# A change to a kernel

A Trainium2 kernel in raw Bass. Each change is traced through the code before it is run; then its result is given, and at the end why.

## The inputs

The reference program's inputs, by name, type and shape:

~~~text
L0_attn_x: float32 [8, 512, 256]
L0_attn_qw: float32 [256, 256]
L0_attn_qb: float32 [256]
L0_attn_kw: float32 [256, 256]
L0_attn_vw: float32 [256, 256]
L0_attn_vb: float32 [256]
L0_attn_ow: float32 [256, 256]
L0_attn_ob: float32 [256]
L0_attn_lna_w: float32 [256]
L0_attn_lnb_w: float32 [256]
L0_attn_lnc_w: float32 [16]
L0_attn_lnd_w: float32 [16]
L0_attn_lqw: float32 [16, 16]
L0_attn_lqb: float32 [16]
L0_attn_lkw: float32 [16, 16]
L0_attn_lkb: float32 [16]
L0_attn_lvw: float32 [16, 16]
L0_attn_lvb: float32 [16]
L0_ffn_router_weight: float32 [32, 256]
L0_ffn_router_bias: float32 [32]
L0_ffn_gate_w: float32 [32, 128, 256]
L0_ffn_up_w: float32 [32, 128, 256]
L0_ffn_down_w: float32 [32, 256, 128]
L0_ffn_shared_gate_w: float32 [256, 256]
L0_ffn_shared_up_w: float32 [256, 256]
L0_ffn_shared_down_w: float32 [256, 256]
~~~

## The kernel

This version passes the check below. Parts that the changes do not touch are left out, as marked.

~~~python
import itertools
from contextlib import ExitStack
import numpy as np
import concourse.bass as bass
from concourse import mybir
F32 = mybir.dt.float32
BF16 = mybir.dt.bfloat16
I32 = mybir.dt.int32
U16 = mybir.dt.uint16
U32 = mybir.dt.uint32
ALU = mybir.AluOpType
ACT = mybir.ActivationFunctionType
AX = mybir.AxisListType
P = 128
BATCH, CTX, D = 8, 512, 256
HEADS, HD = 16, 16
ROWS = 16
TOKENS = BATCH * CTX
TT = TOKENS // P
REST = (CTX - ROWS) // ROWS
E, I, TOPK = 32, 128, 4
GROUPS, GSIZE, TOPG = 4, 8, 2
PAIRS = TOKENS * TOPK
# ... lines 24 to 28 left out
ROUTE_SCALE = 2.5
CAP = TOKENS + P
SPARE = E * CAP
CAP_TILES = CAP // P
USED_MOST = (PAIRS + E * (P - 1)) // P
# ... lines 34 to 41 stand in the diff
FIXED = 137
PART = 11
LATER = [(a, a + PART) for a in range(FIXED, USED_MOST, PART)]
assert LATER[-1][1] == USED_MOST
MOVES = 4
RING = MOVES * TOPK
NARROW = 26
def place_of(u):
    return u % (RING // 2) if u < RING + RING // 2 else u % RING
def before_in_place(u):
    return [v for v in range(max(u - RING, 0), u) if place_of(v) == place_of(u)][-1:]
# ... lines 53 to 56 left out
MOVED = [[n for n in range(TT - 1) if move_of(n) == m] for m in range(MOVES)]
ROW = D + 1
PITCH = D + 16
EARLY = 32
assert EARLY <= (PARTS[1][1] - 1) * TOPK - E * (P - 1) // P
# ... lines 62 to 70 stand in the diff
ADD_IN_LOOP = {3: 13, 6: 14, 7: 15}
ATT_STEPS = 4 + 6 * ITERATIONS - 1 + 2
LOGIT_STEPS = [4 + 6 * it + 2 for it in range(ITERATIONS)]
ROOTS = [1, 1, *GROUPS_OF_TILES[0:4]]
LAST_KEYS = 4 + 6 * (ITERATIONS - 1) + 3
SHARED = TT // 2
# ... lines 77 to 181 left out
def build_program(nc, x, qkvo, gate_up, down, sh_gate_up, sh_down, router, rows, cols, local, out,
                  tokens_dram, pairs_dram):
    ctx = ExitStack()
    with ctx:
        def sb(name, shape, dt=F32):
            return ctx.enter_context(nc.sbuf_tensor(name, shape, dt))
        def sem(name):
            return ctx.enter_context(nc.semaphore(name))
        two_banks = [ctx.enter_context(nc.psum_tensor(f"two_banks{i}", [P, 2, 512], F32)) for i in range(4)]
        bank = [two_banks[i // 2][:, i % 2, :] for i in range(8)]
# ... lines 192 to 195 left out
        x_sb = sb("x_sb", [P, TT, D])
# ... lines 197 to 207 left out
        prefix = [by_expert(sum(spans), k) for k in range(len(PARTS))]
# ... lines 209 to 221 left out
        wts = sb("wts", [P, TT, TOPK])
        slot_i = sb("slot_i", [P, TT * TOPK], I32)
        pause = sb("pause", [P, TT * TOPK], BF16)
        pair_ids = sb("pair_ids", [P, TT * TOPK], I32)
        used = sb("used", [1, 4], I32)
        tables = sb("tables", [1, 2, TABLE], I32)
        chunk = sb("chunk", [P, 3, E + 1])
        blank_at = sb("blank_at", [1, E], I32)
        first_slot = sb("first_slot", [P, E])
# ... lines 231 to 236 left out
        work = routing[:, 4 * TT * E:].rearrange("p (m n) -> p m n", m=3)
        def piece(k, n=1):
            return scratch[:, k * TT * E:(k + n) * TT * E]
        sc3 = piece(0).rearrange("p (t e) -> p t e", e=E)
        sel = piece(1)
        hot_0 = piece(2)[:, 0:E // 2].bitcast(BF16)
        tmp3 = work[:, 0, :].rearrange("p (t e) -> p t e", e=E)
        def att(k, n=1):
            return scratch[:, 2 * TT * E + TT * E // 2 + k * D:2 * TT * E + TT * E // 2 + (k + n) * D]
        work_flat = work[:, :, :].rearrange("p m n -> p (m n)")
        def att_w(k, n=1):
            return work_flat[:, k * D:(k + n) * D]
# ... lines 249 to 255 stand in the diff
        iota_g = sb("iota_g", [P, GROUPS])
        iota_u = sb("iota_u", [P, 2])
        ecol = sb("ecol", [P, 8])
        loopb = sb("loopb", [P, 26 * D])
        def lb(k, n=1):
            return loopb[:, k * D:(k + n) * D]
        xg = lb(0, 17)[:, 0:RING * PITCH].rearrange("p (r d) -> p r d", d=PITCH)
        more = work[:, 1:3, :].rearrange("p a n -> p (a n)")
        yb = [more[:, k * D:(k + 1) * D] for k in range(OUTS)]
# ... lines 265 to 270 stand in the diff
        xnT_0 = att(2).rearrange("p (c t) -> p c t", c=KC)
        pair_hid_0 = lb(18).rearrange("p (m t) -> p m t", m=2)
        xg_last = lb(19, 5)[:, 0:TOPK * PITCH].rearrange("p (r d) -> p r d", d=PITCH)
        pair_hid = lb(19, 4).rearrange("p (m t) -> p m t", m=2)
        table_out = sb("table_out", [P, 16])
# ... lines 276 to 280 left out
        batch_mask = sb("batch_mask", [P, 2, ROWS])
        spread = att_mem_b[:, 0:4 * P].rearrange("p (g a t) -> p g a t", g=4, a=4)
        local_sb = sb("local_sb", [P, 3, HD])
        blockw = lb(23, 3).rearrange("p (m h d) -> p m h d", m=6, d=HD)[:, 0:3]
        ones_f = lb(23, 3)[:, 4 * P:5 * P]
        at_a, at_b, at_c = att(0), att(1), att(2)
        staged_w = sb("staged_w", [P, 2, KC, 2 * I])
        at_d = staged_w[:, 0, 0, :]
        inT = att(3, 2).rearrange("p (m c t) -> p m c t", m=2, c=KC)
        at_T = att(5).rearrange("p (c t) -> p c t", c=KC)
        late_work = att(5)[:, 0:3 * E].rearrange("p (m n) -> p m n", m=3)
# ... lines 292 to 299 left out
        stop_i = sb("stop_i", [P, 1], I32)
# ... lines 301 to 334 left out
        moved = [sem(f"moved{r}") for r in range(RING)]
# ... lines 336 to 339 left out
        xg_in = [sem(f"xg_in{r}") for r in range(RING)]
        scattered = [sem(f"scattered{k}") for k in range(OUTS)]
# ... lines 342 to 345 left out
        hid_ready = sem("hid_ready")
# ... lines 347 to 349 left out
        gate_done = sem("gate_done")
        up_done = sem("up_done")
        pair_silu_done = sem("pair_silu_done")
        pair_hid_ready = sem("pair_hid_ready")
        pair_y_done = sem("pair_y_done")
# ... lines 355 to 360 stand in the diff
        stored = sem("stored")
        turn_ps = [bank[0][:, 0:D].rearrange("p (c t) -> p c t", c=KC),
                   bank[1][:, 0:D].rearrange("p (c t) -> p c t", c=KC)]
        diff_ps = bank[1][:, D:D + 1]
        early_turn_ps = [bank[0 if n % 2 == 0 and n < LATE_TURNS else 7][:, 0:D].rearrange("p (c t) -> p c t", c=KC)
                         for n in range(TT)]
        logit_ps = [bank[4], bank[5]]
        late_logit_ps = bank[7][:, D:2 * D]
        rank_ps = [bank[1][:, 0:8 * E], bank[1][:, 8 * E:16 * E], bank[1][:, 0:15 * E], bank[5][:, D:D + E]]
# ... lines 370 to 375 stand in the diff
        gate_ps, up_ps = bank[2], bank[3]
        pair_y_ps = bank[6].rearrange("p (i d) -> p i d", i=2)
        logit_0_ps = bank[7][:, D:D + E]
        gate_0_ps, up_0_ps = bank[4][:, 0:D], bank[4][:, D:2 * D]
        pair_y_0_ps = bank[5][:, 0:D]
        def y_ps(u):
            return bank[6 + u % 2][:, 0:D]
        x_rest = x[:, ROWS:CTX, :].rearrange("b (q j) d -> q b (j d)", j=REST)
        out_rest = out[:, ROWS:CTX, :].rearrange("b (q j) d -> q b (j d)", j=REST)
        pair_tiles = pairs_dram.rearrange("(p t k) d -> p t (k d)", t=TT, k=TOPK)
# ... lines 386 to 388 left out
        def _(sp):
            sp.dma_start(x_sb[:, 0, :], x[:, 0:ROWS, :]).then_inc(att_x_in, 16)
            sp.dma_start(row_sb[:, 0:FIRST_ROWS], rows[:, 0:FIRST_ROWS].to_broadcast([P, FIRST_ROWS])).then_inc(ob_in, 16)
            for g, (a, b) in enumerate(GROUPS_OF_TILES):
                sp.dma_start(x_sb[:, a:b, :].rearrange("p j d -> p (j d)"),
# ... lines 394 to 396 left out
                elif g == 2:
                    sp.dma_start(row_sb[:, FIRST_ROWS:], rows[:, FIRST_ROWS:].to_broadcast([P, ROW_LEN - FIRST_ROWS])
                                 ).then_inc(small_in, 16)
                elif g == 3:
# ... lines 401 to 409 left out
            sp.wait_ge(slots_ready, len(PARTS))
# ... lines 411 to 414 left out
            sp.wait_ge(pair_added, 10)
# ... lines 416 to 418 left out
            sp.wait_ge(up_done, SHARED - 2)
            sp.wait_ge(pair_added, KEPT_IN_XNT)
            sp.dma_start(gu_w[:, 26:E - 2], gate_up[:, 26:E - 2]).then_inc(gu_in[1], 16)
            sp.wait_ge(up_done, SHARED)
# ... lines 423 to 427 left out
            def make_blank(e):
                if e == 0:
                    sp.wait_ge(blanks_known, 1)
                first = e // EIDS * EIDS
                if first not in blanks_at:
                    _, blanks_at[first] = nc.values_load_multi_w_load_instructions(
                        blank_at[0:1, first:first + EIDS], engines=(mybir.EngineType.SP,), min_val=0, max_val=SPARE - P,
                        skip_runtime_bounds_check_because="a slot of an expert that is followed by P or more rows of its own")
                sp.dma_start(slots_dram[bass.ds(blanks_at[first][e % EIDS], P), :], blank[:, :]).then_inc(blanked, 16)
            rows_at = {}
            def load_row(u):
                first = u // EIDS * EIDS
                if first not in rows_at:
                    _, rows_at[first] = nc.values_load_multi_w_load_instructions(
                        tables[0:1, 1, first:first + EIDS], engines=(mybir.EngineType.SP,), min_val=0,
                        max_val=SPARE, skip_runtime_bounds_check_because="clamped to the spare rows where the table is made")
                return rows_at[first][u % EIDS]
            def load_tile(u):
                r = place_of(u)
                for v in before_in_place(u):
                    sp.wait_ge(x_turned, v + 1)
                    sp.wait_ge(scattered[v % OUTS], 16 * (v // OUTS + 1))
# ... lines 450 to 455 stand in the diff
                for k in range(TOPK):
                    sp.wait_ge(moved[move_of(n) * TOPK + k], 16 * (MOVED[move_of(n)].index(n) + 1))
            for u in range(FIXED):
# ... lines 459 to 470 stand in the diff
                    load_tile(u)
            slots = sp.value_load(used[0:1, 0:1], min_val=0, max_val=USED_MOST)
            used_parts(sp, slots, part)
# ... lines 474 to 497 stand in the diff
            made = [0]
            def const(ins):
                made[0] += 1
                ins.then_inc(consts_made, 1)
# ... lines 502 to 514 left out
            const(pool.memset(ones_b[:, :], 1.0))
            for mask, n, width in ((head_mask, HEADS // 2, HD), (quad_mask, 4, 32)):
                const(pool.memset(mask[:, :], 1.0))
                const(pool.affine_select(mask[:, :], mask[:, :], [[-width, n]], ALU.is_ge, 0.0, base=0,
                                         channel_multiplier=1))
                const(pool.affine_select(mask[:, :], mask[:, :], [[width, n]], ALU.is_ge, 0.0, base=width - 1,
# ... lines 521 to 523 left out
            pool.iota(blank[:, D:ROW].bitcast(I32), [[0, 1]], base=PAIRS, channel_multiplier=0).then_inc(blank_made, 1)
# ... lines 525 to 527 left out
            for g in range(4):
                q = batch_mask[32 * g:32 * g + 32]
                const(pool.affine_select(q[:, 0, :], q[:, 0, :], [[0, ROWS]], ALU.is_ge, MASKED, base=ROWS - 1,
                                         channel_multiplier=-1))
                const(pool.affine_select(q[:, 1, :], q[:, 1, :], [[0, ROWS]], ALU.is_ge, MASKED, base=-ROWS,
# ... lines 533 to 551 left out
            def move(n):
                t = (n + 1) % TT
                if t == 0:
                    pool.wait_ge(slots_ready, len(PARTS) + 1)
                else:
                    pool.wait_ge(slots_ready, 1 + [a <= t < b for a, b in PARTS].index(True))
                pool.wait_ge(staged, 2 * n + 2)
                if n >= NARROW:
                    for k in range(TOPK):
                        pool.wait_ge(moved[move_of(n - MOVES) * TOPK + k], 16 * (MOVED[move_of(n - MOVES)].index(n - MOVES) + 1))
# ... lines 562 to 569 left out
            def scatter(u):
                pool.wait_ge(y_ready, u + 1)
                pool.indirect_dma_start(out=pairs_dram,
# ... lines 573 to 575 left out
                                        oob_is_err=False).then_inc(scattered[u % OUTS], 16)
# ... lines 577 to 584 left out
            def part(a, b):
                for u in range(a, b):
                    scatter(u)
                for k in range(OUTS):
                    pool.wait_ge(scattered[k], 16 * len(range(k, b, OUTS)))
# ... lines 590 to 592 left out
        def _(act):
# ... lines 594 to 619 left out
            def stage(n):
# ... lines 621 to 625 left out
                if n < TT - 1:
                    for k in range(TOPK):
                        wait_if(act, moved[r + k], 16 * MOVED[move_of(n)].index(n))
                else:
                    act.wait_ge(pair_y_done, SHARED)
                act.activation(rows_of[:, :, 0:D], x_sb[:, t, :].unsqueeze(1).to_broadcast([P, TOPK, D]),
                               ACT.Identity, bias=shift[:, t:t + 1], scale=rstd[:, t:t + 1]).then_inc(staged, 1)
                act.activation(rows_of[:, :, D:ROW].rearrange("p r a -> p (r a)").bitcast(I32),
                               pair_ids[:, t * TOPK:(t + 1) * TOPK], ACT.Copy).then_inc(staged, 1)
            def work(step):
                for kind, j in fill(FILL_ACT, step):
# ... lines 637 to 647 left out
                    elif kind == "C":
# ... lines 649 to 652 left out
                        else:
                            act.wait_ge(logits_done, b - 1 if j < len(PARTS) else TT)
# ... lines 655 to 669 left out
                    elif kind == "E":
                        load_table(ACT.Exp)
                        act.wait_ge(att_exp, 2 * j + 1)
                        act.activation(prob, prob, ACT.Exp, scale=float(HD) ** -0.5).then_inc(att_exp, 1)
# ... lines 674 to 692 left out
            def gate(u):
                act.wait_ge(gu_done, u + 1)
                wait_if(act, hid_ready, u - 1)
                act.activation(silu[:, u % 2, 0:I], bank[2 + u % 2][:, 0:I], ACT.Silu).then_inc(silu_done, 1)
            def keep_y(u):
                act.wait_ge(y_done, u + 1)
                wait_if(act, scattered[u % OUTS], 16 * (u // OUTS))
                act.activation(yb[u % OUTS], y_ps(u), ACT.Copy).then_inc(y_ready, 1)
            def part(a, b):
                keep_x(a)
                keep_x(a + 1)
                for u in range(a, b):
# ... lines 705 to 711 left out
                    if u == SHARE_STEP:
                        act.wait_ge(gate_done, SHARED + 1)
# ... lines 714 to 721 left out
        def _(pe):
            pe.wait_ge(consts_made, 4)
            turned = [0]
            def turn(n):
# ... lines 726 to 730 left out
                elif n >= 2:
# ... lines 732 to 736 left out
            def logits(n, o):
                pe.wait_ge(xnT_ready, n + 1)
                for c in range(KC):
                    ins = pe.matmul(o, xnT[:, n, c, :] if n < TT - 1 else xnT_0[:, c, :], rt_w[:, c, :], start=(c == 0), stop=(c == KC - 1),
                                    skip_group_check=True)
                ins.then_inc(logits_done, 1)
            def logits_of_tile(n):
# ... lines 744 to 752 left out
                part, at = [(k, n + 1 - a) for k, (a, b) in enumerate(PARTS) if a <= n + 1 < b][0]
                logits(n, logit_ps[part][:, at * E:(at + 1) * E])
            def rank(part):
                pe.wait_ge(hot_ready, part + 1)
                if part < len(PARTS):
                    a, b = PARTS[part]
                    pe.matmul(rank_ps[part], ones_b[:, :], prefix[part][:, :, 0:b - a].rearrange("p e t -> p t e"), start=True,
                              stop=False, skip_group_check=True)
                    ins = pe.matmul(rank_ps[part], lower[:, :], hot[part][:, :, 1:].rearrange("p e t -> p t e"), start=False,
                                    stop=True, skip_group_check=True)
# ... lines 763 to 768 stand in the diff
                ins.then_inc(rank_done, 1)
            def gate_or_up(i, weights, o):
                q, m = divmod(i, 2)
                n = wide(i)
                for c in range(KC):
# ... lines 774 to 776 left out
            def gate_up_of_first():
                pe.wait_ge(xnT_ready, TT)
                for part, o, done in ((0, gate_0_ps, gate_done), (I, up_0_ps, up_done)):
                    for m in range(2):
                        for c in range(KC):
                            ins = pe.matmul(o[:, m * P:(m + 1) * P], sgu_w[:, m, c, part:part + I], xnT_0[:, c, :],
                                            start=(c == 0), stop=(c == KC - 1))
                    ins.then_inc(done, 1)
            def down_of_first():
                pe.wait_ge(pair_hid_ready, SHARED + 1)
# ... lines 787 to 789 left out
            def work(step):
                for kind, j in fill(FILL_PE, step):
                    if kind == "T":
                        turn(j)
                    elif kind == "L":
# ... lines 795 to 797 left out
                    elif kind == "X":
# ... lines 799 to 801 left out
                    elif kind == "Y":
                        turn_table(1)
                    elif kind == "G":
# ... lines 805 to 823 left out
            def turn_table(nth):
                pe.wait_ge(ecol_ready, nth)
# ... lines 826 to 918 left out
            def gate_up_of(u):
                pe.wait_ge(xT_ready, u + 1)
                pe.wait_ge(weights_staged, u + 1)
                if u == 0:
                    pe.wait_ge(pair_silu_done, SHARED)
                elif u == 1:
                    pe.wait_ge(pair_hid_ready, SHARED)
                wait_if(pe, hid_ready, u - 1)
# ... lines 927 to 931 left out
            def down_of(u, eid):
                pe.wait_ge(hid_ready, u + 1)
                if u == 0:
                    pe.wait_ge(dn_in[0], 64)
                    pe.wait_ge(dn_in[1], 16)
                    pe.wait_ge(pair_kept, SHARED)
# ... lines 938 to 942 left out
            def part(a, end):
# ... lines 944 to 978 left out
        def _(dve):
            done = [0]
            def seq(ins):
                done[0] += 1
                ins.then_inc(dve_seq, 1)
                dve.wait_ge(dve_seq, done[0])
# ... lines 985 to 991 left out
            def shifts(a, b):
                root()
                dve.scalar_tensor_tensor(shift[:, a:b], mv[:, a:b, 0:1].rearrange("p t a -> p (t a)"), -1.0,
                                         rstd[:, a:b], ALU.mult, ALU.mult).then_inc(norm_ready, 1)
# ... lines 996 to 1019 left out
            def chosen(a, b, nth, work):
                n = b - a
                TG = n * GROUPS
                dve.wait_ge(scores_done, nth)
# ... lines 1024 to 1054 left out
                for d, c in enumerate(wins, 1):
                    seq(dve.tensor_tensor(beats[:, :, 0:GROUPS - d], beats[:, :, 0:GROUPS - d], c, ALU.add))
                    seq(dve.tensor_tensor(beats[:, :, d:GROUPS], beats[:, :, d:GROUPS], c, ALU.subtract))
                yield
                seq(dve.tensor_scalar(small[:, 5, 0:TG], small[:, 1, 0:TG], float(GROUPS - TOPG), None, ALU.is_ge))
                seq(dve.tensor_tensor(s8, s8, small[:, 5, 0:TG].unsqueeze(2).to_broadcast([P, TG, GSIZE]), ALU.mult))
# ... lines 1061 to 1064 left out
                seq(dve.memset(top8[:, a:b, TOPK:], HUGE))
                masked = work[:, 0, 0:n * E].rearrange("p (t e) -> p t e", e=E)
# ... lines 1067 to 1072 left out
                else:
                    k = nth - 1
                    if k:
                        dve.tensor_copy(hot[k][:, :, 0], prefix[k - 1][:, :, spans[k - 1] // E - 1])
                    seq(dve.tensor_scalar(hot[k][:, :, 1:], masked.rearrange("p t e -> p e t"), -HUGE, None, ALU.is_equal))
                    dve.tensor_tensor_scan(prefix[k].rearrange("p e t -> p (e t)"), resets[k].rearrange("p e t -> p (e t)"),
                                           hot[k].rearrange("p e t -> p (e t)"), 0.0, ALU.mult, ALU.add
                                           ).then_inc(hot_ready, 1)
                yield
            def slots_of(a, b, nth, counts, start, chosen_of):
                n = b - a
                placed_ab = placed3[:, a:b]
                dve.wait_ge(rank_done, nth)
                seq(dve.tensor_tensor(placed_ab, counts.rearrange("p (t e) -> p t e", e=E),
                                      start[:, :].unsqueeze(1).to_broadcast([P, n, E]), ALU.add))
                seq(dve.tensor_tensor(placed_ab, chosen_of, placed_ab, ALU.mult))
                yield
                for t in range(a, b):
                    ins = dve.max(top8[:, t, :], placed3[:, t, :])
                seq(ins)
# ... lines 1093 to 1099 stand in the diff
                                                                                   hot[k][:, :, 1:].rearrange("p e t -> p t e")))
                      for k in range(len(PARTS))]
            pieces.append(itertools.chain(chosen(0, 1, len(PARTS) + 1, late_work),
                                          slots_of(0, 1, len(PARTS) + 1, rank_ps[-1], next_slot,
                                                   hot_0[:, :].unsqueeze(1))))
# ... lines 1105 to 1110 stand in the diff
            before, taken = chunk[:, 0, :], chunk[:, 1, :]
            def passed_by_early():
                passed, steps = e_row[:, 5, :], e_row[:, 6, :]
                seq(dve.tensor_tensor(passed, ends, iota_u[:, 0:1].to_broadcast([P, E]), ALU.is_le))
                seq(dve.tensor_tensor(steps, passed, step, ALU.mult))
                dve.tensor_reduce(ecol[:, 4:5], passed, AX.X, ALU.add)
# ... lines 1117 to 1122 stand in the diff
            def early_table():
                seq(dve.tensor_tensor_scan(ends, chunk[:, 2, 0:E], counts, 0.0, ALU.add, ALU.add))
                seq(dve.tensor_scalar(step, counts, -1.0, float(CAP_TILES), ALU.mult, ALU.add))
                seq(dve.tensor_scalar(before[:, 1:], ends, float(EARLY), None, ALU.min))
                seq(dve.tensor_tensor(taken[:, 0:E], before[:, 1:], before[:, 0:E], ALU.subtract))
                passed_by_early()
                seq(dve.tensor_tensor(ecol[:, 1:2], ecol[:, 6:7], iota_u[:, 0:1], ALU.add))
                dve.tensor_scalar(ecol[:, 1:2], ecol[:, 1:2], float(SPARE // P), None, ALU.min).then_inc(ecol_ready, 1)
            def keep_early_table():
                dve.wait_ge(table_turned, 1)
# ... lines 1133 to 1175 stand in the diff
                seq(dve.scalar_tensor_tensor(ecol[:, 2:4], ecol[:, 6:8], taken[:, 0:1], iota_u[:, :], ALU.add, ALU.add))
                dve.tensor_scalar(ecol[:, 2:4], ecol[:, 2:4], -float(EARLY), float(SPARE // P), ALU.add, ALU.min
                                  ).then_inc(ecol_ready, 1)
            def keep_late_table():
                dve.wait_ge(table_turned, 2)
                late = TABLE - P
                dve.tensor_copy(tables[0:1, 0, EARLY:P], table_ps[:, 0, EARLY:])
                dve.tensor_copy(tables[0:1, 0, P:], table_ps[:, 1, 0:late])
                dve.tensor_scalar(tables[0:1, 1, EARLY:P], table_ps[:, 2, EARLY:], float(P), None, ALU.mult)
                dve.tensor_scalar(tables[0:1, 1, P:], table_ps[:, 3, 0:late], float(P), None, ALU.mult
# ... lines 1186 to 1190 left out
            def statistic(k):
# ... lines 1192 to 1194 left out
                elif k in (1, 4):
# ... lines 1196 to 1198 left out
                elif k == 2:
                    shifts(a, b)
                elif k == 6:
                    shifts(*GROUPS_OF_TILES[2])
                else:
                    seq(dve.tensor_scalar(var_e[:, a:b], mv[:, a:b, 1:2].rearrange("p t a -> p (t a)"), EPS, None, ALU.add))
                    newton(rstd[:, a:b], var_e[:, a:b], half_root[:, 0:b - a])
                    dve.scalar_tensor_tensor(shift[:, a:b], mv[:, a:b, 0:1].rearrange("p t a -> p (t a)"), -1.0,
                                             rstd[:, a:b], ALU.mult, ALU.mult).then_inc(norm_ready, 1)
# ... lines 1208 to 1223 left out
            def add_pair(j):
                dve.wait_ge(pair_kept, j + 1)
                dve.wait_ge(staged, 2 * min(2 * j + 2, TT - 1))
                if j < SHARED - 1:
                    x_of = x_sb[:, 2 * j + 1:2 * j + 3, :].rearrange("p t d -> p (t d)")
                    dve.tensor_tensor(x_of, x_of, pair_kept_in[j], ALU.add).then_inc(pair_added, 1)
                else:
                    dve.tensor_tensor(x_sb[:, TT - 1, :], x_sb[:, TT - 1, :], pair_kept_in[j], ALU.add).then_inc(pair_added, 1)
            def work(step):
# ... lines 1233 to 1346 left out
            for it in range(ITERATIONS):
# ... lines 1348 to 1362 left out
                dve.tensor_tensor(prob3, prob3, per_row(hst[:, 0, :]), ALU.subtract).then_inc(att_exp, 1)
# ... lines 1364 to 1380 left out
            to_pe(dve.copy_predicated(att_out[:, 2, :], stop_i[:, 0:1].to_broadcast([P, D]), att_out[:, 1, :]))
# ... lines 1382 to 1390 left out
            dve.scalar_tensor_tensor(shift[:, 0:1], mv[:, 0, 0:1], -1.0, rstd[:, 0:1], ALU.mult, ALU.mult
                                     ).then_inc(norm_ready, 1)
            work(ATT_STEPS)
            sum4 = small[:, 6, 0:TT]
            def weights(part):
                h, part = divmod(part, 3 * TOPK + 2)
                a, b = HALVES[h]
                k, op = divmod(part, 3)
                if k < TOPK and op == 0:
                    seq(dve.tensor_tensor(tmp3[:, a:b], placed3[:, a:b], top8[:, a:b, k:k + 1].to_broadcast([P, b - a, E]),
                                          ALU.is_equal))
                elif k < TOPK and op == 1:
                    seq(dve.tensor_tensor(tmp3[:, a:b], tmp3[:, a:b], sc3[:, a:b], ALU.mult))
                elif k < TOPK:
                    seq(dve.tensor_reduce(wts[:, a:b, k:k + 1], tmp3[:, a:b], AX.X, ALU.add))
                elif op == 0:
                    seq(dve.tensor_reduce(sum4[:, a:b], wts[:, a:b, :], AX.X, ALU.add))
                    seq(dve.tensor_scalar(sum4[:, a:b], sum4[:, a:b], 1e-20, None, ALU.add))
                else:
                    seq(dve.reciprocal(sum4[:, a:b], sum4[:, a:b]))
                    seq(dve.tensor_scalar(sum4[:, a:b], sum4[:, a:b], ROUTE_SCALE, None, ALU.mult))
                    seq(dve.tensor_tensor(wts[:, a:b, :], wts[:, a:b, :],
                                          sum4[:, a:b].unsqueeze(2).to_broadcast([P, b - a, TOPK]), ALU.mult))
            def hidden(u):
                dve.wait_ge(silu_done, u + 1)
# ... lines 1416 to 1421 stand in the diff
                    first = u // EIDS * EIDS
                    if first not in ids:
                        if first == 0:
                            dve.wait_ge(tables_ready, 1)
                        elif first == EARLY:
# ... lines 1427 to 1442 left out
                for u in range(a, end):
# ... lines 1444 to 1455 left out
                    if u == SHARE_STEP + 1:
                        dve.wait_ge(pair_silu_done, SHARED + 1)
                        dve.wait_ge(up_done, SHARED + 1)
                        dve.tensor_tensor(pair_hid_0.rearrange("p m t -> p (m t)"), pair_hid_0.rearrange("p m t -> p (m t)"),
                                          up_0_ps, ALU.mult).then_inc(pair_hid_ready, 1)
                    elif u == ADD_FIRST:
                        dve.wait_ge(pair_y_done, SHARED + 1)
                        dve.wait_ge(staged, 2 * TT)
# ... lines 1464 to 1485 stand in the diff
    a = {n.replace("L0_attn_", "").replace("L0_ffn_", ""): np.asarray(v) for n, v in inputs.items()}
    def chunked(w):
        w = w.reshape(*w.shape[:-2], -1, P, w.shape[-1])
        return np.ascontiguousarray(np.moveaxis(w, -2, 0))
    gate_up = np.concatenate([a["gate_w"], a["up_w"]], axis=1).transpose(0, 2, 1)
# ... lines 1491 to 1511 left out
    pairs_dram = nc.dram_tensor("pairs_dram", (PAIRS, D), F32).ap()
# ... lines 1513 to 1515 left out
~~~

## The check

Each version is built for the chip and then run in the instruction-level simulator with its race detector on. The run must end, and the outputs must be finite and agree with the reference within bounds. A version can fail by a data race, a semaphore race, a deadlock, NaN or inf, wrong values, a read of memory that it has not written, or a refusal by the build. The simulator fills memory that was never written with NaN and refuses most reads of bytes that still belong to an earlier tile.

## Change 1, to the kernel above

~~~diff
--- before.py
+++ after.py
@@ -34,8 +34,8 @@
 GROUPS_OF_TILES = [(1, 5), (5, 9), (9, 17), (17, 25), (25, 32)]
 PARTS = [(1, 9), (9, 17), (17, 32)]
 HALVES = [(0, 16), (16, 32)]
-OUT_GROUPS = [(0, 1), (1, 9), (9, 17), (17, 25), (25, 28), (28, 30), (30, 32)]
-LOADS = 8
+OUT_GROUPS = [(1, 9), (9, 17), (17, 19), (0, 1), (19, 25), (25, 28), (28, 30), (30, 32)]
+LOADS = TT - 18
 N_CONSTS = 32
 MAGIC = float(0x5f3759df)
 HUGE = 3e38
@@ -62,9 +62,14 @@
 OUTS = 8
 EIDS = 4
 TABLE = 160
-FULL_LEAST = -(-(PAIRS - E * (P - 1)) // P)
-BLANK_FROM, BLANK_EVERY = 34, 2
-assert EARLY < BLANK_FROM and BLANK_FROM + BLANK_EVERY * (E - 1) < FULL_LEAST
+BLANKS_AT = [5 + e * (EARLY - 6) // (E - 1) for e in range(E)]
+STAGES = [16, 24, TT]
+DONE_BY = [(TOPK * P * t + E * (P - 1)) // P for t in STAGES[:-1]]
+IN_LOOP = 18
+SUM_FROM = 100
+SUM_ORDER = [*range(1, IN_LOOP + 1), 0, *range(IN_LOOP + 1, TT)]
+EARLY_LOADS = 5
+assert STAGES[0] == PARTS[1][1] - 1 and DONE_BY[-1] < FIXED and SUM_FROM + IN_LOOP * TOPK // 2 <= FIXED
 SOON = {29: 1, 30: 3, 31: 9}
 RANK_STEP = 2
 STAGE_IN_LOOP = {0: 29, 2: 30, 3: 31}
@@ -249,7 +254,7 @@
         load4 = gu_w[:, 0:2 * LOADS].rearrange("p (s e) c i -> p s (e c i)", s=LOADS
                                                ).rearrange("p s (k d) -> p s k d", k=TOPK)
         small = sb("small", [P, 7, TT * GROUPS // 2])
-        e_row = sb("e_row", [P, 9, E])
+        e_row = sb("e_row", [P, 10, E])
         top8 = sb("top8", [P, TT, 8])
         lower = sb("lower", [P, P], BF16)
         ones_b = sb("ones_b", [P, P], BF16)
@@ -265,6 +270,8 @@
         silu = att(0).rearrange("p (r n) -> p r n", r=2)
         hid = att(1).rearrange("p (r n) -> p r n", r=2)
         xT = att(3, 2).rearrange("p (r c t) -> p r c t", r=2, c=KC)
+        early4 = [flat.rearrange("p (k d) -> p k d", k=TOPK) for flat in (piece(0), sel, work[:, 0, :], lb(17, 4), lb(21, 4))]
+        assert len(early4) == EARLY_LOADS
         pair_silu = lb(17, 2)
         pair_kept_in = [xnT[:, 2 * j:2 * j + 2].rearrange("p n c t -> p (n c t)") for j in range(KEPT_IN_XNT)] + [
             att_w(0, 2), att_w(2, 2), lb(24, 2), lb(17)]
@@ -355,6 +362,7 @@
         pair_kept = sem("pair_kept")
         pair_added = sem("pair_added")
         parts_scattered = sem("parts_scattered")
+        early_in = [sem(f"early_in{s}") for s in range(EARLY_LOADS)]
         pairs_in = [sem(f"pairs_in{s}") for s in range(LOADS)]
         added = sem("added")
         tile_summed = sem("tile_summed")
@@ -370,6 +378,7 @@
         total_ps = bank[1][:, 15 * E:16 * E]
         last_total_ps = bank[5][:, D + E:D + 2 * E]
         early_total_ps = bank[1][:, 0:E]
+        mid_total_ps = bank[7][:, D + E:D + 2 * E]
         table_ps = bank[1][0:1, :].rearrange("p (k n) -> p k n", k=4)
         att_ps = [bank[4], bank[5], bank[0], bank[5]]
         qkv_ps = [bank[5][:, 0:D], bank[5][:, D:2 * D], bank[4][:, 0:D]]
@@ -450,6 +459,24 @@
                 if not before_in_place(u):
                     sp.wait_ge(moved[r], 16 * len(MOVED[r // TOPK]))
                 sp.dma_start(xg[:, r, 0:ROW], slots_dram[bass.ds(load_row(u), P), 0:ROW]).then_inc(xg_in[r], 16)
+            def store(a, b):
+                if a == 0:
+                    sp.dma_start(out[:, 0:ROWS, :], x_sb[:, 0, :]).then_inc(stored, 16)
+                else:
+                    sp.dma_start(out_rest[:, :, (a - 1) * D:(b - 1) * D],
+                                 x_sb[:, a:b, :].rearrange("p j d -> p (j d)")).then_inc(stored, 16)
+            def load_rows(q):
+                if q == 0:
+                    sp.wait_ge(hid_ready, SUM_FROM - EARLY)
+                    sp.wait_ge(pair_added, SHARED + 1)
+                if q < IN_LOOP:
+                    if q >= EARLY_LOADS:
+                        sp.wait_ge(tile_summed, q - EARLY_LOADS + 1)
+                    sp.dma_start(early4[q % EARLY_LOADS].rearrange("p k d -> p (k d)"), pair_tiles[:, SUM_ORDER[q], :]
+                                 ).then_inc(early_in[q % EARLY_LOADS], 16)
+                else:
+                    sp.dma_start(load4[:, q - IN_LOOP].rearrange("p k d -> p (k d)"), pair_tiles[:, SUM_ORDER[q], :]
+                                 ).then_inc(pairs_in[q - IN_LOOP], 16)
             sp.wait_ge(tables_ready, 1)
             last = PARTS[1][1] - 2
             for n in range(last - MOVES + 1, last + 1):
@@ -459,12 +486,24 @@
                 if u == EARLY:
                     sp.wait_ge(moved_last, 16 * TOPK)
                     sp.wait_ge(tables_ready, 2)
-                if u == FULL_LEAST:
                     sp.wait_ge(blanked, 16 * E)
                 load_tile(u)
-                e, rest = divmod(u - BLANK_FROM, BLANK_EVERY)
-                if 0 <= e < E and rest == 0:
-                    make_blank(e)
+                for e in range(E):
+                    if BLANKS_AT[e] == u:
+                        make_blank(e)
+                q, rest = divmod(u - DONE_BY[0] - RING + 1, 2)
+                if q >= 0 and rest == 0:
+                    load_rows(q)
+            loaded = (FIXED - DONE_BY[0] - RING + 1) // 2
+            for q in range(loaded, STAGES[0]):
+                load_rows(q)
+            store(*OUT_GROUPS[0])
+            for k in range(OUTS):
+                sp.wait_ge(scattered[k], 16 * len(range(k, DONE_BY[1], OUTS)))
+            for q in range(STAGES[0], IN_LOOP):
+                load_rows(q)
+            sp.wait_ge(tile_summed, OUT_GROUPS[1][1] - 1)
+            store(*OUT_GROUPS[1])
             def part(a, b):
                 rows_at.clear()
                 for u in range(a, b):
@@ -474,24 +513,11 @@
             sp.wait_ge(parts_scattered, 1)
             for k in range(OUTS):
                 sp.wait_ge(scattered[k], 16 * len(range(k, FIXED, OUTS)))
-            def store(a, b):
-                if a == 0:
-                    sp.dma_start(out[:, 0:ROWS, :], x_sb[:, 0, :]).then_inc(stored, 16)
-                else:
-                    sp.dma_start(out_rest[:, :, (a - 1) * D:(b - 1) * D],
-                                 x_sb[:, a:b, :].rearrange("p j d -> p (j d)")).then_inc(stored, 16)
-            for n in range(TT):
-                if n >= LOADS:
-                    sp.wait_ge(tile_summed, n - LOADS + 1)
-                sp.dma_start(load4[:, n % LOADS].rearrange("p k d -> p (k d)"), pair_tiles[:, n, :]
-                             ).then_inc(pairs_in[n % LOADS], 16)
-                for a, b in OUT_GROUPS:
-                    if b == n - LOADS + 1:
-                        store(a, b)
-            for a, b in OUT_GROUPS:
-                if b > TT - LOADS:
-                    sp.wait_ge(tile_summed, b)
-                    store(a, b)
+            for q in range(IN_LOOP, TT):
+                load_rows(q)
+            for a, b in OUT_GROUPS[2:]:
+                sp.wait_ge(tile_summed, SUM_ORDER.index(b - 1) + 1)
+                store(a, b)
             sp.wait_ge(stored, 16 * len(OUT_GROUPS))
         @block.gpsimd
         def _(pool):
@@ -763,6 +789,9 @@
                     if part:
                         ins = pe.matmul(early_total_ps if part == 1 else total_ps, ones_b[:, :], prefix[part][:, :, b - a],
                                         start=True, stop=True, skip_group_check=True)
+                    if part == len(PARTS) - 1:
+                        ins = pe.matmul(mid_total_ps, ones_b[:, :], prefix[part][:, :, STAGES[1] + 1 - a], start=True,
+                                        stop=True, skip_group_check=True)
                 else:
                     pe.matmul(rank_ps[part], lower[:, :], hot_0[:, :], start=True, stop=True, skip_group_check=True)
                     ins = pe.matmul(last_total_ps, ones_b[:, :], hot_0[:, :], start=True, stop=True, skip_group_check=True)
@@ -1093,7 +1122,6 @@
                 dve.tensor_scalar(slot_i[:, a * TOPK:b * TOPK].rearrange("p (t k) -> p t k", k=TOPK), top8[:, a:b, 0:TOPK],
                                   -1.0, None, ALU.add).then_inc(slots_ready, 1)
                 yield
-            passed2 = e_row[:, 5:9, :].rearrange("p k e -> p (k e)")
             placed = sel
             placed3 = placed.rearrange("p (t e) -> p t e", e=E)
             pieces = [itertools.chain(chosen(*PARTS[k], k + 1, early_work), slots_of(*PARTS[k], k + 1, rank_ps[k], first_slot,
@@ -1105,6 +1133,7 @@
             def next_of(part):
                 next(pieces[part])
             def know_next():
+                dve.tensor_copy(e_row[:, 8, :], mid_total_ps)
                 seq(dve.tensor_tensor(next_slot[:, :], total_ps, first_slot[:, :], ALU.add))
             total, number, counts, ends, step = (e_row[:, k, :] for k in range(5))
             number = number.bitcast(I32)
@@ -1117,6 +1146,7 @@
                 seq(dve.tensor_reduce(ecol[:, 6:7], steps, AX.X, ALU.add))
                 seq(dve.tensor_scalar(ecol[:, 0:1], ecol[:, 4:5], float(E - 1), None, ALU.min))
             def early_counts():
+                dve.tensor_copy(e_row[:, 7, :], early_total_ps)
                 seq(dve.tensor_copy(number, early_total_ps))
                 seq(dve.tensor_scalar(number, number, 7, None, ALU.logical_shift_right))
                 seq(dve.tensor_copy(counts, number))
@@ -1133,43 +1163,46 @@
                 dve.tensor_copy(tables[0:1, 0, 0:EARLY], table_ps[:, 0, 0:EARLY])
                 dve.tensor_scalar(tables[0:1, 1, 0:EARLY], table_ps[:, 1, 0:EARLY], float(P), None, ALU.mult
                                   ).then_inc(tables_ready, 1)
-            late_ends, late_step = small[:, 4, :], small[:, 5, :]
-            late_n, late_from = passed2[:, 0:2 * E], passed2[:, 2 * E:4 * E]
-            late_passed = small[:, 0:2, :]
-            late_steps = small[:, 2:4, :]
+            spare = small[:, :, :].rearrange("p a n -> p (a n)")
+            late_work_2 = att(5)
+            L = len(STAGES) * E
+            counted = e_row[:, 7:10, :].rearrange("p a e -> p (a e)")
+            edges, late_steps = late_work_2[:, 0:L + E], spare[:, 0:2 * L].rearrange("p (c j) -> p c j", j=L)
+            late_ends, late_step = e_row[:, 1:4, :].rearrange("p a e -> p (a e)"), e_row[:, 4:7, :].rearrange("p a e -> p (a e)")
+            late_number, late_n = spare[:, 2 * L:3 * L].bitcast(I32), spare[:, 3 * L:4 * L]
+            late_passed = spare[:, 2 * L:4 * L].rearrange("p (c j) -> p c j", j=L)
             def late_table():
                 seq(dve.tensor_tensor(total, last_total_ps, next_slot[:, :], ALU.add))
                 dve.tensor_scalar(blank_at[0:1, :], total[0:1, :], -1.0, None, ALU.add).then_inc(blanks_known, 1)
                 yield
-                whole, all_of = late_n[:, 0:E], late_n[:, E:]
-                for over, dst in ((0, whole), (P - 1, all_of)):
-                    seq(dve.scalar_tensor_tensor(number, total, float(over), first_slot[:, :], ALU.add, ALU.subtract))
-                    seq(dve.tensor_scalar(number, number, 7, None, ALU.logical_shift_right))
-                    seq(dve.tensor_copy(dst, number))
+                seq(dve.tensor_tensor(counted[:, 2 * E:], total, first_slot[:, :], ALU.subtract))
+                seq(dve.tensor_scalar(late_number, counted, float(P - 1), None, ALU.add))
+                seq(dve.tensor_scalar(late_number, late_number, 7, None, ALU.logical_shift_right))
+                dve.tensor_copy(edges[:, 0:E], taken[:, 0:E])
+                seq(dve.tensor_copy(edges[:, E:], late_number))
                 yield
-                dve.tensor_copy(late_from[:, 0:E - 1], taken[:, 1:E])
-                dve.tensor_scalar(late_from[:, E - 1:E], whole[:, 0:1], -float(E * CAP_TILES), None, ALU.add)
-                dve.tensor_copy(late_from[:, E:2 * E - 1], whole[:, 1:])
-                dve.memset(late_from[:, 2 * E - 1:], 0.0)
-                dve.tensor_tensor(late_step[:, 0:E], whole, taken[:, 0:E], ALU.subtract)
-                seq(dve.tensor_tensor(late_step[:, E:], all_of, whole, ALU.subtract))
-                for h in range(2):
-                    ins = dve.tensor_tensor_scan(late_ends[:, h * E:(h + 1) * E], chunk[:, 2, 0:E],
-                                                 late_step[:, h * E:(h + 1) * E], 0.0, ALU.add, ALU.add)
+                seq(dve.tensor_tensor(late_n, edges[:, E:], edges[:, 0:L], ALU.subtract))
+                for a in range(0, L, E):
+                    ins = dve.tensor_tensor_scan(late_ends[:, a:a + E], chunk[:, 2, 0:E], late_n[:, a:a + E], 0.0, ALU.add, ALU.add)
                 seq(ins)
-                seq(dve.tensor_scalar(late_ends[:, E:], late_ends[:, E:], late_ends[:, E - 1:E], None, ALU.add))
+                for a in range(E, L, E):
+                    seq(dve.tensor_scalar(late_ends[:, a:a + E], late_ends[:, a:a + E], late_ends[:, a - 1:a], None, ALU.add))
                 yield
-                seq(dve.tensor_scalar(used[0:1, 0:1], late_ends[0:1, 2 * E - 1:], float(EARLY), None, ALU.add))
-                seq(dve.scalar_tensor_tensor(late_step, late_from, float(CAP_TILES), late_n, ALU.add, ALU.subtract))
+                seq(dve.tensor_scalar(used[0:1, 0:1], late_ends[0:1, L - 1:], float(EARLY), None, ALU.add))
+                seq(dve.scalar_tensor_tensor(late_step, edges[:, 1:L + 1], float(CAP_TILES), edges[:, E:], ALU.add, ALU.subtract))
+                for a in range(E, L, E):
+                    dve.tensor_scalar(late_step[:, a - 1:a], late_step[:, a - 1:a], -float(E * CAP_TILES), None, ALU.add)
                 for c in range(2):
                     ins = dve.tensor_scalar(late_passed[:, c, :], late_ends, iota_u[:, c:c + 1], -float(EARLY),
                                             ALU.subtract, ALU.is_le)
                 seq(ins)
                 yield
-                seq(dve.tensor_tensor(late_steps, late_passed, late_step.unsqueeze(1).to_broadcast([P, 2, 2 * E]), ALU.mult))
+                seq(dve.tensor_tensor(late_steps, late_passed, late_step.unsqueeze(1).to_broadcast([P, 2, L]), ALU.mult))
                 dve.tensor_reduce(ecol[:, 4:6], late_passed, AX.X, ALU.add)
                 seq(dve.tensor_reduce(ecol[:, 6:8], late_steps, AX.X, ALU.add))
-                seq(dve.tensor_scalar(ecol[:, 0:2], ecol[:, 4:6], float(E), -float(E), ALU.is_ge, ALU.mult))
+                dve.tensor_scalar(ecol[:, 0:2], ecol[:, 4:6], float(E), -float(E), ALU.is_ge, ALU.mult)
+                seq(dve.tensor_scalar(ecol[:, 2:4], ecol[:, 4:6], float(2 * E), -float(E), ALU.is_ge, ALU.mult))
+                seq(dve.tensor_tensor(ecol[:, 0:2], ecol[:, 0:2], ecol[:, 2:4], ALU.add))
                 seq(dve.tensor_tensor(ecol[:, 4:6], ecol[:, 4:6], ecol[:, 0:2], ALU.add))
                 seq(dve.tensor_scalar(ecol[:, 0:2], ecol[:, 4:6], float(E - 1), None, ALU.min))
                 yield
@@ -1416,6 +1449,21 @@
                 wait_if(dve, y_done, u - 1)
                 dve.tensor_tensor(hid[:, u % 2, 0:I], silu[:, u % 2, 0:I], bank[2 + u % 2][:, I:2 * I], ALU.mult
                                   ).then_inc(hid_ready, 1)
+            def add_rows(q, k):
+                t = SUM_ORDER[q]
+                if q < IN_LOOP:
+                    arrived, row_of, nth = early_in[q % EARLY_LOADS], early4[q % EARLY_LOADS][:, k, :], q // EARLY_LOADS + 1
+                else:
+                    arrived, row_of, nth = pairs_in[q - IN_LOOP], load4[:, q - IN_LOOP, k, :], 1
+                if k == 0:
+                    dve.wait_ge(arrived, 16 * nth)
+                else:
+                    dve.wait_ge(added, q // 2 * 2 * (TOPK - 1) + 2 * (k - 1) + q % 2 + 1)
+                ins = dve.scalar_tensor_tensor(x_sb[:, t, :], row_of, wts[:, t, k:k + 1], x_sb[:, t, :], ALU.mult, ALU.add)
+                if k < TOPK - 1:
+                    ins.then_inc(added, 1)
+                else:
+                    ins.then_inc(tile_summed, 1)
             def part(a, end):
                 ids = {}
                 def stage_weights(u):
@@ -1464,22 +1512,17 @@
                         dve.tensor_tensor(x_sb[:, 0, :], x_sb[:, 0, :], pair_y_0_ps, ALU.add).then_inc(pair_added, 1)
                     if 14 <= u < 14 + 2 * (3 * TOPK + 2):
                         weights(u - 14)
+                    elif SUM_FROM <= u < SUM_FROM + IN_LOOP * TOPK // 2:
+                        pair, k = divmod(u - SUM_FROM, TOPK)
+                        for q in (2 * pair, 2 * pair + 1):
+                            add_rows(q, k)
             part(0, FIXED)
             slots = dve.value_load(used[0:1, 0:1], min_val=0, max_val=USED_MOST)
             used_parts(dve, slots, part)
-            for n in range(0, TT, 2):
+            for pair in range(IN_LOOP // 2, TT // 2):
                 for k in range(TOPK):
-                    for i, m in enumerate((n, n + 1)):
-                        if k == 0:
-                            dve.wait_ge(pairs_in[m % LOADS], 16 * (m // LOADS + 1))
-                        else:
-                            dve.wait_ge(added, n * (TOPK - 1) + 2 * (k - 1) + i + 1)
-                        ins = dve.scalar_tensor_tensor(x_sb[:, m, :], load4[:, m % LOADS, k, :],
-                                                       wts[:, m, k:k + 1], x_sb[:, m, :], ALU.mult, ALU.add)
-                        if k < TOPK - 1:
-                            ins.then_inc(added, 1)
-                        else:
-                            ins.then_inc(tile_summed, 1)
+                    for q in (2 * pair, 2 * pair + 1):
+                        add_rows(q, k)
 def kernel(**inputs):
     import concourse.bacc as bacc
     from concourse.bass_utils import run_bass_kernel_spmd
~~~

### Trace

1. The diff, hunk by hunk.
 - Constants: `OUT_GROUPS` reordered, `LOADS = 14`, new `BLANKS_AT`, `STAGES`, `DONE_BY`, `IN_LOOP = 18`, `SUM_FROM = 100`, `SUM_ORDER`, `EARLY_LOADS = 5`.
 - `e_row` grows to 10 rows; `early4` is five views over `piece(0)`, `sel`, `work[:, 0, :]`, `lb(17, 4)`, `lb(21, 4)`.
 - New semaphores `early_in[0..4]`; `pairs_in` has 14; `mid_total_ps` lies in bank 7, columns D+E to D+2E.
 - SP: `store` moved up, `load_rows(q)` added, blanks made at u = 5..31, row loads inside the tile loop and after it, last loads and stores rewritten.
 - PE: one more matmul in `rank(2)`.
 - DVE: `passed2` removed, two copies added into `e_row` rows 7 and 8, `late_table` rewritten for three stages, `add_rows` added, called in the loop and at the end.

2. Constants by hand. `DONE_BY[0] = (512*16 + 32*127)//128 = 12256//128 = 95`; `DONE_BY[1] = 16352//128 = 127`. The assert holds: 16 == 17 - 1, 127 < 137, 100 + 36 = 136 <= 137. `SUM_ORDER` is 1..18, 0, 19..31, so q = 0..15 are tiles 1..16, and q = 16, 17 are tiles 17, 18.

3. Views. `load4` takes `gu_w[:, 0:28]`, 14 entries, indices q - 18 = 0..13. Each `early4` entry has 4*256 = 1024 columns. `xg` fills 16*272 = 4352 = 17*256 columns, so `lb(17, 4)` starts just past it. `sc3`, `placed` and `tmp3` are last read by the printed code in `weights`, u = 14..41; `load_rows(0)` waits `hid_ready >= 68` and `pair_added >= 17`, which is past that and past the pair buffers. These closings rest on those two waits.

4. Does `mid_total_ps` hold tiles 1..24? `prefix[2]` has the carry in column 0, and `STAGES[1] + 1 - a` is 25 - 17 = 8, so it adds tiles 17..24. Correct. The matmul's `start=True` clears bits over bank 7, but PE issues it after `hot_ready` 3, hence after the logits it replaces were scored. Whether a later bank 7 write meets the DVE copy in `know_next` turns on the schedule of fills, which is left out.

5. The late table. `edges` holds `taken` and the three rounded-up counts, 128 of `att(5)`'s 256 columns. Segment j runs from `edges[j]` to `edges[E+j]`. `late_step[j] = edges[j+1] + CAP_TILES - edges[E+j]`, less E*CAP_TILES at j = 31 and 63: that is the jump to the next expert, or back to expert 0. Past j = 95 the number is at least E*CAP_TILES and is clamped. `late_passed` covers the dead `late_number` and `late_n`, columns 192..383 of `small`; `sum4` is at 384. Expert ids subtract 32 at 32 and again at 64 passed. The generator keeps five yields before its tail, so that table adds up.

6. Blanks. The last e = 31 is made at u = 5 + 26 = 31, and u = 32 waits `blanked >= 16*E`, so 32 blanks precede. At u = 5 SP waits `blanks_known`; which step the DVE reaches that in is left out. `RANK_STEP = 2` is consistent with it; no fault is shown.

7. When are the pair rows read? `q, rest = divmod(u - 95 - 16 + 1, 2)` is divmod(u - 110, 2). At u = 110, `load_tile` has waited for the scatter of v = 94, and the preceding trips for 87..93, which on eight cumulative semaphores covers tiles 0..94. That is 95 tiles, so tiles 1..16 are complete. Each reuse of a `yb` buffer waits for its previous scatter, so these counts cannot be filled by a later one.

8. Progress. The DVE needs q = 0 at u = 100, while SP has it after loading 110, needing only scatter 94. q = 12 comes at u = 134 needing scatter 118; the DVE wants it at 124. q = 5 waits `tile_summed >= 1`, met at DVE step 103. q = 16 waits for tile 126 to be scattered, and the DVE wants it at step 132. No cycle appears.

9. How many loads does the loop issue? u runs 110, 112, ..., 136, since FIXED - 1 = 136. At u = 136, u - 110 = 26, so q = 13 with rest 0 and `load_rows(13)` is issued. That is 14 loads, q = 0..13.
 After the loop: `loaded = (FIXED - DONE_BY[0] - RING + 1) // 2` = (137 - 95 - 16 + 1)//2 = 27//2 = 13. Then `for q in range(loaded, STAGES[0])` runs 13, 14, 15. Is q = 13 issued twice? Yes: an odd count of 27 steps has 14 even offsets, and the floor gives 13.

10. What orders the two? Both are preceded by `sp.wait_ge(tile_summed, q - EARLY_LOADS + 1)`, which is 9 both times, already met at the second. Nothing waits on `early_in[3]` between them. Both write the same `early4[3]`, which is `lb(17, 4)`, from tile 14. By the Trainium skill's page on DMA, two DMAs on one queue are not ordered in their writes; only a full completion semaphore orders them. So they are unordered writes of the same bytes.

11. The reader. `add_rows(13, 0)` waits `early_in[3] >= 16 * (13 // 5 + 1)` = 48. Increments are q = 3, 8, 13, and 13 again: 64 in all. The wait can be met by the first copy, while the second is still writing the bytes that `scalar_tensor_tensor` reads, or by a mix of both copies' partial increments. Nothing ever waits for 64. The data written is the same, so values would likely stay right.

12. The rest. Final loads q = 18..31 follow `parts_scattered` and the scatter counts; `stored` gets eight increments of 16, matching `len(OUT_GROUPS)`. Stores wait `SUM_ORDER.index(b - 1) + 1`: for (17, 19) 18, for (0, 1) 19. The `added` count for pair 9 is 9*6 = 54 on entry, as `q // 2 * 2 * 3` gives.

13. Forecast: the duplicate load is certain on every schedule. It first appears as two unordered DMA writes of `early4[3]`, then as a write against the DVE's read; the ambiguous wait at 48 is a semaphore race in the same place and the second candidate. A data race is expected first.

Verdict before the run: it fails with a data race (chance of passing: 5 in 100).

### Result

The version failed with a data race.

~~~text
RaceCondition: Single-core race (core 0)
WRITE(loopb) without proper synchronization with prior op WRITE(loopb) that updates early_in3 to 48, but this WRITE only waited on early_in3 >= 32. Both are SDMA packets (numbered per (queue, engine) ring, over the whole run, in the order their producers registered them): prior is packets on HWDGE queue of SP (qSPDynamicHW) engines 0,1,2,3,4,5,6,7,8,9,10,11,12,13,14,15 (#205 on engine 0); current is packets on HWDGE queue of SP (qSPDynamicHW) engines 0,1,2,3,4,5,6,7,8,9,10,11,12,13,14,15 (#206 on engine 0): same ring (engine 0), but no packet from #205 up to (not including) #206 carries DMB or [cut]
Prior Instruction I-1621 :  SP DMACopy wait:S[tile_summed]>=9 out=[dt.float32@loopb_set+4352:[[6656, 128], [1, 1024]]] in=[dt.float32@pairs_dram_set+14336:[[32768, 128], [1, 1024]]] queue=qSPDynamicHW mode=Copy oob_is_err=True cce_op=AluOpType.bypass single_packet=False ant_dge_precooked=True  update:S[early_in3]+=16
Current Instruction I-1623 :  SP DMACopy wait:S[tile_summed]>=9 out=[dt.float32@loopb_set+4352:[[6656, 128], [1, 1024]]] in=[dt.float32@pairs_dram_set+14336:[[32768, 128], [1, 1024]]] queue=qSPDynamicHW mode=Copy oob_is_err=True cce_op=AluOpType.bypass single_packet=False ant_dge_precooked=True  update:S[early_in3]+=16
~~~

## Trying a fix

Steps 9 and 10 found it: I-1621 and I-1623 are both `load_rows(13)`, each behind `tile_summed` >= 9, writing `early4[3]` and counting on `early_in3`. A repair must make `loaded` 14, rounding up, so the trailing loop starts with q = 14.

~~~diff
--- before.py
+++ after.py
@@ -495,5 +495,5 @@
                 if q >= 0 and rest == 0:
                     load_rows(q)
-            loaded = (FIXED - DONE_BY[0] - RING + 1) // 2
+            loaded = (FIXED - DONE_BY[0] - RING + 2) // 2
             for q in range(loaded, STAGES[0]):
                 load_rows(q)
~~~

`loaded` becomes 28 // 2 = 14, so q = 0 to 13 are issued in the loop and 14, 15 after it, each once. `early_in3` then ends at 48, the count that `add_rows(13, 0)` awaits. No space or semaphore is added. The remaining risk is a later fault that the race hid, in the loads after the loop, the three-stage late table or the final stores; their printed counts agree, so a pass is likely. Chance of passing: 85 in 100.

The patched version passed the check.

The run confirms that the duplicate was the reported race and that no later fault the check sees stood behind it; nothing was run on a chip. The patch cures the fault: q = 13 keeps its load inside the loop, and no overlap is given up. "A repair must make `loaded` 14" is too strong: bounding the loop's loads by `q < loaded` would serve too. No hunk was proven alone.

## Why change 1 failed

Two DMA writes of the same bytes must be ordered by something that shows the first one complete, here a wait on its completion count, made directly or through another engine; sharing a ring does not supply that order, as the Trainium skill's DMA page has it. Before the change one loop, `for n in range(TT)`, issued each tile's load once, and a reused buffer waited for its previous tile to be summed.

A chip can be harmed (not run). Identical source bytes make the write pair itself mild, but `add_rows(13, 0)` can pass while both copies raise `early_in[3]`. By the same page, two DMAs in flight on one semaphore can satisfy a wait before either has fully landed, so some partitions could still hold q = 8's rows.

The trace in hindsight. The forecast was right. Step 9 decided it by the count of loads, and step 10 named the reported buffer, tile and wait.

One false step: 11, "The data written is the same, so values would likely stay right". The mix of partial increments named in that same step can total 16 before either copy has landed whole, leaving tile 9's rows from q = 8.

The ambiguous wait at 48 is gone in the patched version, where `early_in[3]` gets exactly three loads.

Steps 4 and 6 rested on left-out lines (the fills, and when the DVE reaches `blanks_known`). The patched version's pass shows no checker fault there; it does not settle the chip.

To carry over. When a loop with a stride issues loads and a second loop finishes the rest, count the trips by hand: n steps starting on a hit give n / s loads, rounded up, at stride s. Where s does not divide n, a second loop that starts from the floor issues one load twice, here on the same buffer and semaphore.
